# A change to a kernel

A Trainium2 kernel in raw Bass. Each change is traced through the code before it is run; then its result is given, and at the end why.

## The inputs

The reference program's inputs, by name, type and shape:

~~~text
x: float32 [8, 512, 256]
ctx_1024: float32 [8, 512, 256]
L0_attn_w_qkv: float32 [256, 768]
L0_attn_w_proj: float32 [256, 256]
L0_xattn_Wq: float32 [256, 256]
L0_xattn_bq: float32 [256]
L0_xattn_Wk: float32 [256, 256]
L0_xattn_bk: float32 [256]
L0_xattn_Wv: float32 [256, 256]
L0_xattn_bv: float32 [256]
L0_xattn_Wo: float32 [256, 256]
L0_xattn_bo: float32 [256]
L0_ffn_wqkv: float32 [2, 256, 1536]
L0_ffn_q_scale: float32 [2, 64]
L0_ffn_k_scale: float32 [2, 64]
L0_ffn_wo: float32 [2, 512, 256]
L0_ffn_ln_g: float32 [2, 256]
L0_ffn_ln_b: float32 [2, 256]
L0_ffn_w1: float32 [2, 256, 1364]
L0_ffn_b1: float32 [2, 1364]
L0_ffn_w2: float32 [2, 682, 256]
L0_ffn_b2: float32 [2, 256]
~~~

## The kernel

This version passes the check below. Parts that the changes do not touch are left out, as marked.

~~~python
from contextlib import ExitStack
import numpy as np
import concourse.bass as bass
from concourse import mybir
F32 = mybir.dt.float32
F32R = mybir.dt.float32r
BF16 = mybir.dt.bfloat16
ALU = mybir.AluOpType
ACT = mybir.ActivationFunctionType
AX = mybir.AxisListType.X
P = 128
S = 512
D = 256
NB = 8
# ... lines 15 to 17 left out
def f(ap):
    return ap.bitcast(F32)
def head_stages():
    out, late, spare = [], [], []
    def misc(*stage):
        bank = spare.pop(0)
        spare.append(bank)
        out.append(stage + (bank,))
    def place(stages):
        now = late[:]
        late.clear()
        for s in now + stages:
# ... lines 30 to 33 left out
            if s[0] in ("rope2", "bias1"):
                late.append(("split",) + s[1:])
    for step in range(-1, NV + 2):
        a, b, p, o = step, step - 1, step + 1, step - 2
        has_a, has_b, has_p, has_o = 0 <= a < NV, 0 <= b < NV, p < NV, 0 <= o < NV
        if step == NV + 1:
            out.append(("load_qkv", 0))
        spare[:] = [7] if has_a and has_b else [7, 4, 5] if has_b else [7, 0, 2]
        at = [[] for _ in range(33)]
        if has_b:
            at[0].append(("maxtr", b, 1))
        if has_a:
            at[1].append(("val", a, 0))
            at[3].append(("val", a, 1))
            at[16].append(("maxrows", a, 0))
            at[18].append(("maxtr", a, 0))
            at[32].append(("maxrows", a, 1))
        if p == NB:
            at[3].append(("load_w", 1))
        if has_o:
# ... lines 54 to 62 stand in the diff
            at[4].append(("tr", p, 0))
            at[6].append(("tr", p, 1))
            if p >= NB:
                order = [("bias1", p, 0, 0), ("bias1", p, 0, 1), ("ctx", p), ("bias1", p, 1, 0), ("bias1", p, 1, 1)]
                slots = (8, 10, 12, 16, 22)
            else:
                order = [(n, p, qk, tile) for tile in range(2) for qk in range(2) for n in ("rope1", "rope2")]
                slots = (8, 10, 12, 14, 20, 21, 24, 25)
            for i, c in zip(slots, order):
                at[i].append(c)
            at[17].append(("stack", p, 0))
            if p >= NB:
                at[18].append(("add_bo", p))
            at[32].append(("stack", p, 1))
        for g in range(4):
            for k in range(4):
                for half in range(2):
                    if has_b:
                        out.append(("score", b, g, k, half))
# ... lines 82 to 93 left out
def window_stages(L, chores):
    out = []
    for n in range(-1, NU + 2):
        A, B, C, Q = n, n - 1, n - 2, n + 1
# ... lines 98 to 116 left out
    return out + [("barrier",)]
# ... lines 118 to 121 left out
def mlp_stages(L, chores):
# ... lines 123 to 143 left out
    return out + [("barrier",)]
def all_stages():
    qkv = [("split_qkv", 0, k) for k in range(10)]
    out = [("load_w", 0)] + head_stages() + [("barrier",), ("window_consts",), ("rot", 0)] + window_first(0) + qkv[:6] + [("load_mlp", 0)]
# ... lines 148 to 154 left out
def bank_turns(stages):
    turns, n, fills = {}, [0] * 8, [0] * 8
    def use(key, bank, counted=1):
# ... lines 158 to 160 left out
    for s in stages:
        kind, a = s[0], s[1:]
        if kind in ("tr", "rope1", "rope2", "bias1", "val", "maxtr", "inv", "scale", "proj", "amax"):
# ... lines 164 to 174 left out
        elif kind == "wscore":
            use(s, 4 + a[2] % 2)
        elif kind == "wpt":
            use(s, 6 + a[2] % 2)
        elif kind == "wpv" and a[2] == 3:
            use(("wo", a[0], a[1]), 3, 0)
        elif kind in ("wot", "wout"):
            use(s, 2)
        elif kind == "mtr":
            use(s, (6, 7)[a[2]])
        elif kind == "mup":
            if a[2] < 5:
                use(("gate",) + a, 2 * (a[2] % 2) + 1)
            use(s, 2 * (a[2] % 2))
        elif kind == "mdown":
            use(s, 4 + a[2] % 2)
    return turns
STAGES = all_stages()
# ... lines 193 to 201 stand in the diff
    [f"qkv_in{k}" for k in range(10)] + [f"mlp_in{k}" for k in range(14)] + ["qkv_hi", "qkv_lo", "mlp_hi", "mlp_lo"] +
    ["sq", "sumsq", "sumsq_max", "rnorm", "roped", "qk_normed", "qkt_hi", "negmax", "wpv", "recip", "o_hi"] +
    ["xs_zero", "xs_in0", "xs_in1", "mstats", "mmean", "mvar", "mrstd", "hn", "ht_hi", "ht_lo", "gate5", "u_hi", "u_lo", "y_in", "x_b2", "x_res",
     "fstats", "fmean", "fvar", "frstd", "fnormed", "out"]
)
def build(nc, t):
    with ExitStack() as ctx:
        sem = {n: ctx.enter_context(nc.semaphore("s_" + n)) for n in SEMS}
        PS = ctx.enter_context(nc.psum_tensor("PS", [P, 8, 512], F32))
        X = ctx.enter_context(nc.sbuf_tensor("X", [P, NB, 4, D], F32))
        ident = ctx.enter_context(nc.sbuf_tensor("ident", [P, P], F32))
        mhalf = ctx.enter_context(nc.sbuf_tensor("mhalf", [P, 16], F32))
        def aliases(*tensors):
            with ExitStack() as c:
                return [c.enter_context(nc.sbuf_tensor(*a)) for a in tensors]
        WQ0, WOF0 = aliases(("WQ0", [P, 2, 2, 1536], F32), ("WOF0", [P, 4, 2, D], F32))
# ... lines 218 to 226 stand in the diff
            PT = sb("PT", [P, 2, 4, S], F32)
            OT = sb("OT", [P, 2, S], F32)
            OC = sb("OC", [P, 2, S], F32)
            SM = sb("SM", [16, S], F32)
# ... lines 231 to 249 stand in the diff
        W10, W20 = aliases(("W10", [P, 2, 2, 1408], F32), ("W20", [P, 6, 2, D], F32))
        W1 = sb("W1", [P, 2, 2, 1408], F32R)
        W2 = sb("W2", [P, 6, 2, D], F32R)
        rot = sb("rot", [P, 4, 4, 64], F32)
        mask = sb("mask", [P, 2, 256], BF16)
        identbf = sb("identbf", [P, P], BF16)
        cols = sb("cols", [P, 2, 16], F32)
        b2 = sb("b2", [P, 2, D], F32)
        XS, HN, ST = aliases(("XS", [P, 2, 4, P], F32), ("HN", [P, 2, 4, D], F32), ("ST", [P, 2, 128], F32))
        XT = sb("XT", [P, 2, 2, 2, S + 2], F32R)
        qks = sb("qks", [P, 2, 4, 64], F32)
        mk = sb("mk", [P, 256], F32)
        with ExitStack() as c3:
            sb = lambda n, s, d: c3.enter_context(nc.sbuf_tensor(n, s, d))
            qT = sb("qT", [P, 2, 4, 2, P], F32R)
            kT = sb("kT", [P, 4, 2, S], F32R)
            V = sb("V", [P, 4, S], F32)
            SQ = sb("SQ", [P, 2, S], F32)
# ... lines 268 to 277 left out
        sb = lambda n, s, d: ctx.enter_context(nc.sbuf_tensor(n, s, d))
# ... lines 279 to 284 left out
        LNF = sb("LNF", [P, 2, 64], F32)
# ... lines 286 to 298 left out
        def drains(*stage):
            return sem[f"drained{TURNS[stage][0]}"]
        def n_xhi(vb, i):
            return 2 * vb + i + 1 if vb < NB else 2 * NB + 4 * (vb - NB) + i + 1
        def n_split(vb, qk, tile):
            return 4 * vb + (2 * tile + qk if vb < NB else 2 * qk + tile) + 1
        barriers = {}
        def barrier(e):
            k = barriers[e] = barriers.get(e, 0) + 1
            e.drain().then_inc(sem["barrier"], 1)
            e.wait_ge(sem["barrier"], 5 * k)
# ... lines 310 to 334 left out
        def tensor(pe):
            def tr(vb, half, bank):
                if vb < NB:
                    if vb == 0:
                        pe.wait_ge(sem["ident"], 16)
# ... lines 340 to 345 left out
                m.then_inc(fills("tr", vb, half), 1)
# ... lines 347 to 351 left out
            def weights_ready(kind, j):
                pe.wait_ge(sem["w_lo"], 8 * kind + 2 * j + 2)
            def rope1(vb, qk, tile, bank):
                pe.wait_ge(*drained("tr", vb, 0))
                pe.wait_ge(*drained("tr", vb, 1))
                weights_ready(0, qk)
                vacant(pe, "rope1", vb, qk, tile)
                project(vb, qk, tile, qk, bank).then_inc(fills("rope1", vb, qk, tile), 1)
            def rope2(vb, qk, tile, bank):
                pe.wait_ge(sem["w_rot"], 2 * qk + 2)
                vacant(pe, "rope2", vb, qk, tile)
                project(vb, qk, tile, 3 + qk, bank).then_inc(fills("rope2", vb, qk, tile), 1)
            def bias1(vb, qk, tile, bank):
                if qk:
                    pe.wait_ge(sem["ctx_lo"], 2 * (vb - NB) + 2)
                else:
                    pe.wait_ge(*drained("tr", vb, 0))
                    pe.wait_ge(*drained("tr", vb, 1))
                weights_ready(1, qk)
                vacant(pe, "bias1", vb, qk, tile)
                project(vb, qk, tile, qk, bank).then_inc(fills("bias1", vb, qk, tile), 1)
            def val(vb, half, bank):
                weights_ready(int(vb >= NB), 2)
                vacant(pe, "val", vb, half)
                for i in range(2):
                    tok = slice((2 * half + i) * P, (2 * half + i + 1) * P)
                    for kc in range(2):
                        m = terms(PS[:, bank, i * D:(i + 1) * D], (xT[:, kc, 0, tok], xT[:, kc, 1, tok]),
# ... lines 380 to 409 stand in the diff
                    if vb == 0:
                        pe.wait_ge(sem["zero6"], 1)
                        pe.wait_ge(sem["ones_v"], 1)
                    pe.wait_ge(*drained("val", vb, 0))
                    pe.wait_ge(*drained("val", vb, 1))
                pe.wait_ge(*drained("score", vb, g, kt, 0))
                pe.wait_ge(*drained("score", vb, g, kt, 1))
                if kt == 0 and (vb or g):
                    pe.wait_ge(sem["ot"], 4 * vb + g)
                for hh in range(4):
                    m = pe.matmul(PS[32 * hh:32 * hh + 17, 6, :], VP[:, vb % 2, kt, 4 * g + hh, :], PT[:, kt % 2, hh, :],
                                  start=kt == 0, stop=kt == 3)
                m.then_inc(sem["pv"], 1)
            def inv(vb, bank):
                pe.wait_ge(sem["oc0"], 160 * (vb + 1))
                pe.wait_ge(sem["oc1"], 160 * (vb + 1))
                vacant(pe, "inv", vb)
                for i in range(4):
                    m = pe.transpose(PS[:, bank, 16 * i:16 * i + 16], SM[:, i * P:(i + 1) * P], ident[0:16, 0:16])
                m.then_inc(fills("inv", vb), 1)
            def scale(vb, tile, bank):
                pe.wait_ge(sem["recip_rows"], vb + 1)
                vacant(pe, "scale", vb, tile)
# ... lines 433 to 435 left out
                m.then_inc(fills("scale", vb, tile), 1)
            def proj(vb, half, bank):
# ... lines 438 to 446 left out
                m.then_inc(fills("proj", vb, half), 1)
# ... lines 448 to 478 left out
            def wscore(L, u, hp):
# ... lines 480 to 490 left out
                for x, y in ((0, 0), (0, 1), (1, 0)):
                    for h in range(2):
                        hh = window_heads(hp)[h]
                        rows = slice(64 * (hh % 2), 64 * (hh % 2) + 64)
# ... lines 495 to 563 left out
            does = dict(tr=tr, rope1=rope1, rope2=rope2, bias1=bias1, val=val, amax=amax, maxtr=maxtr, score=score, pv=pv, inv=inv,
                        scale=scale, proj=proj, wtr=wtr, wqk=wqk, wval=wval, wqkt=wqkt, wscore=wscore, wpt=wpt, wpv=wpv, wot=wot,
                        wout=wout, mtr=mtr, mup=mup, mdown=mdown, barrier=lambda: barrier(pe))
            for s in STAGES:
                if s[0] in does:
                    does[s[0]](*s[1:])
        def scalar(act):
            def load_w(kind):
                for j in range(4):
                    for kc in range(2):
                        raw, hi, _ = weight_source(kind, j, kc)
                        act.wait_ge(sem[f"w_in{2 * j + kc}"], 16 * (kind + 1))
                        act.copy(hi, raw).then_inc(sem["w_hi"], 1)
            def tr(vb, half, bank):
                act.wait_ge(*filled("tr", vb, half))
                if vb and half == 0:
                    act.wait_ge(*filled("val", vb - 1, 1))
                act.copy(xT[:, half, 0], PS[:, bank, :]).then_inc(sem["x_hi"], 1)
            def ctx(vb):
                act.wait_ge(sem["ctx_in"], 16 * (vb - NB + 1))
                act.wait_ge(*filled("bias1", vb, 0, 1))
# ... lines 585 to 591 stand in the diff
                    act.wait_ge(sem[f"heads{2 if qk else tile}"], 16 * n)
            def rope2(vb, qk, tile, bank):
                act.wait_ge(sem["rope_sum"], n_split(vb, qk, tile))
                heads_free(vb, qk, tile)
                first_part(vb, qk, tile)
            def bias1(vb, qk, tile, bank):
# ... lines 598 to 612 stand in the diff
                if vb == 0:
                    act.wait_ge(sem["ones_v"], 1)
                if vb >= 2 and half == 0:
                    act.wait_ge(sem["pv"], 16 * (vb - 1))
                act.wait_ge(*filled("val", vb, half))
                src = PS[:, bank, :].rearrange("p (t h d) -> p t h d", t=2, d=16)
                for i in range(2):
                    m = act.copy(VP[:, vb % 2, 2 * half + i, :, 0:16], src[:, i])
                m.then_inc(drains("val", vb, half), 1)
# ... lines 622 to 630 stand in the diff
                if i >= 2:
                    act.wait_ge(sem["pv"], i - 1)
                act.activation(PT[:, kt % 2, 2 * p:2 * p + 2], PS[:, 2 * p:2 * p + 2, :], ACT.Exp).then_inc(drains("score", vb, g, kt, p), 1)
            def pv(vb, g, kt):
                if kt < 3:
                    return
                act.wait_ge(sem["pv"], 16 * vb + 4 * g + 4)
                if vb or g >= 2:
                    act.wait_ge(sem[f"oc{g % 2}"], 80 * (2 * vb + g // 2))
                act.copy(OT[:, g % 2], PS[:, 6, :]).then_inc(sem["ot"], 1)
            def inv(vb, bank):
                act.wait_ge(*drained("inv", vb))
                if vb:
                    act.wait_ge(*filled("scale", vb - 1, 1))
                if NB <= vb + 2 < NV:
                    act.wait_ge(sem["ctx_lo"], 2 * (vb + 2 - NB) + 2)
                act.copy(RCX[:], RCT[:].unsqueeze(2).broadcast_to([P, 64, 16])).then_inc(sem["recip_rows"], 1)
            def scale(vb, tile, bank):
                act.wait_ge(*drained("scale", vb, tile))
                if vb and tile == 0:
                    act.wait_ge(*filled("proj", vb - 1, 1))
                act.copy(OCr[:, tile, 0], OC[:, tile]).then_inc(sem["oc_hi"], 1)
            def split_qkv(L, k):
                hi, _, raw, _ = qkv_source(k)
                act.wait_ge(sem[f"qkv_in{k}"], 16 * (L + 1))
                act.copy(hi, raw).then_inc(sem["qkv_hi"], 1)
            def split_mlp(L, k):
                hi, _, raw, _ = mlp_source(k)
                act.wait_ge(sem[f"mlp_in{k}"], 16 * (L + 1))
                act.copy(hi, raw).then_inc(sem["mlp_hi"], 1)
            def wtr(L, b, half):
# ... lines 662 to 666 left out
                act.copy(XT[:, b % 2, half, 0, half:half + S], PS[:, 2, :]).then_inc(sem["xt_hi"], 1)
# ... lines 668 to 673 left out
            def wval(L, u):
# ... lines 675 to 677 left out
                act.copy(V[:, u % 4], PS[:, 0, :]).then_inc(drains("wval", L, u), 1)
            def wqkt(L, u, part):
# ... lines 680 to 688 left out
                act.copy(dst, PS[:, 2 - part, :].rearrange("p (c t) -> p c t", t=P)).then_inc(sem["qkt_hi"], 1)
            def wscore(L, u, hp):
# ... lines 691 to 701 left out
                m.then_inc(drains("wscore", L, u, hp), 1)
            def wpt(L, u, hp):
                bank = TURNS["wpt", L, u, hp][0]
                src = PS[:, bank, :].rearrange("p (h j q) -> p h j q", h=2, j=2)
                dst = PTB[:, hp].rearrange("p (h j) q -> p h j q", h=2)
                if u % 4 == 0:
                    src, dst = src[:, :, 1], dst[:, :, 1]
# ... lines 709 to 711 left out
                act.copy(dst, src).then_inc(drains("wpt", L, u, hp), 1)
            def wot(L, u):
# ... lines 714 to 716 left out
                act.copy(OTr[:, 0], PS[:, 2, :].rearrange("p (c t) -> p c t", t=P)).then_inc(sem["o_hi"], 1)
            def mtr(L, b, half):
# ... lines 719 to 721 left out
                act.copy(HT[:, b % 2, half, 0], TT[:]).then_inc(sem["ht_hi"], 1)
            def mup(L, b, c):
                q, n = c % 2, P if c < 5 else 64
                turn = 6 * (NB * L + b) + c
                if c < 5:
                    act.wait_ge(*filled("gate", L, b, c))
                    gate, bias, done = PS[:, 2 * q + 1, :], cols[:, L, 5 + c:6 + c], drains("gate", L, b, c)
                else:
                    act.wait_ge(*filled("mup", L, b, c))
                    gate, bias, done = PS[64:P, 2 * q, :], cols[64:P, L, 10:11], sem["gate5"]
                if c >= 2:
                    act.wait_ge(*drained("mup", L, b, c - 2))
                elif b:
                    act.wait_ge(*drained("mup", L, b - 1, c + 4))
                act.activation(G[0:n, q], gate, ACT.Gelu, bias=bias).then_inc(done, 1)
                act.wait_ge(*drained("mup", L, b, c))
# ... lines 738 to 744 stand in the diff
                if s[0] in does:
                    does[s[0]](*s[1:])
# ... lines 747 to 762 stand in the diff
            def ctx(vb):
                for kc in range(2):
                    dve.wait_ge(sem["x_hi"], n_xhi(vb, 2 + kc))
                    dve.tensor_tensor(xT[:, kc, 1], cst[:, kc], f(xT[:, kc, 0]), ALU.subtract).then_inc(sem["ctx_lo"], 1)
            def rope1(vb, qk, tile, bank):
                if vb == 0 and qk == 0 and tile == 0:
# ... lines 769 to 775 stand in the diff
                dve.wait_ge(*filled("rope2", vb, qk, tile))
                dve.scalar_tensor_tensor(out=TM[:, qk, 1], in0=PS[:, bank, :], scalar=1.0 if qk else 0.25, in1=tab[:, 1],
                                         op0=ALU.mult, op1=ALU.mult).then_inc(drains("rope2", vb, qk, tile), 1)
            def val(vb, half, bank):
                if vb < NB:
                    return
                if vb == NB:
                    dve.wait_ge(sem["bvo"], 16)
                if half == 0:
                    dve.wait_ge(sem["pv"], 16 * (vb - 1))
                dve.wait_ge(*filled("val", vb, half))
                src = PS[:, bank, :].rearrange("p (t h d) -> p t h d", t=2, d=16)
                for i in range(2):
                    m = dve.tensor_tensor(VP[:, vb % 2, 2 * half + i, :, 0:16], src[:, i], bb[:, 0].rearrange("p (h d) -> p h d", d=16), ALU.add)
                m.then_inc(drains("val", vb, half), 1)
            def amax(vb, h, qt, bank):
# ... lines 792 to 811 stand in the diff
                    dve.wait_ge(sem["recip_rows"], vb)
                dve.reciprocal(RCT[:], PS[:, bank, 0:64]).then_inc(drains("inv", vb), 1)
            def scale(vb, tile, bank):
                dve.wait_ge(*filled("scale", vb, tile))
                dve.tensor_tensor(OC[:, tile], OC[:, tile], PS[:, bank, :], ALU.mult).then_inc(drains("scale", vb, tile), 1)
            def proj(vb, half, bank):
# ... lines 818 to 820 left out
                T = LNT[:, half]
                dve.wait_ge(*filled("proj", vb, half))
                if cross:
                    dve.wait_ge(sem["x_bo"], vb - NB + 1)
                dve.tensor_tensor(xx, PS[:, bank, :].rearrange("p (t d) -> p t d", t=2), xx, ALU.add).then_inc(drains("proj", vb, half), 1)
                dve.wait_ge(*drained("proj", vb, half))
                for i in range(2):
                    dve.bn_stats(T[:, 6 * i:6 * i + 6], X[:, b, 2 * half + i]).then_inc(sem["stats"], 1)
# ... lines 829 to 832 left out
            def norm(vb, half):
                if vb < NV - 1:
                    return
                b, T = vb % NB, LNT[:, half]
# ... lines 837 to 841 left out
            def window_consts():
# ... lines 843 to 845 left out
                dve.tensor_copy(identbf[:], ident[:]).then_inc(sem["mask"], 1)
# ... lines 847 to 852 left out
            def split_qkv(L, k):
                if L == 0:
                    hi, lo, raw, _ = qkv_source(k)
                    dve.wait_ge(sem["qkv_hi"], k + 1)
                    dve.tensor_tensor(lo, raw, f(hi), ALU.subtract).then_inc(sem["qkv_lo"], 1)
# ... lines 858 to 861 left out
            def wtr(L, b, half):
                dve.wait_ge(sem["xt_hi"], 2 * (NB * L + b) + half + 1)
                hi, lo = (XT[:, b % 2, half, k, half:half + S] for k in range(2))
                dve.tensor_tensor(lo, PS[:, 2, :], f(hi), ALU.subtract).then_inc(drains("wtr", L, b, half), 1)
            def wqk(L, u, part):
# ... lines 867 to 879 left out
                m.then_inc(drains("wqk", L, u, part), 1)
# ... lines 881 to 887 left out
            def wqkt(L, u, part):
                dve.wait_ge(sem["qkt_hi"], 2 * (NU * L + u) + part + 1)
                hi, lo = (qT[:, u % 2, :, k] if part == 0 else kT[:, :, k, (u % 4) * P:(u % 4 + 1) * P] for k in range(2))
# ... lines 891 to 914 left out
            def wot(L, u):
                dve.wait_ge(sem["o_hi"], NU * L + u + 1)
                dve.tensor_tensor(OTr[:, 1], PS[:, 2, :].rearrange("p (c t) -> p c t", t=P), f(OTr[:, 0]), ALU.subtract).then_inc(
                    drains("wot", L, u), 1)
            def wout(L, u):
# ... lines 920 to 923 left out
                dve.tensor_tensor(X[:, b, i], PS[:, 2, 0:D], X[:, b, i], ALU.add).then_inc(drains("wout", L, u), 1)
# ... lines 925 to 927 left out
            def mstat(L, b):
                s, n = b % 2, 8 * (NB * L + b)
                T = ST[:, s]
# ... lines 931 to 934 left out
                for i in range(4):
                    dve.bn_stats(T[:, 12 * i:12 * i + 6], X[:, b, i, 0:P]).then_inc(sem["mstats"], 1)
                    dve.bn_stats(T[:, 12 * i + 6:12 * i + 12], XS[:, s, i]).then_inc(sem["mstats"], 1)
# ... lines 938 to 941 left out
            def mnorm(L, b):
                s = b % 2
                T = ST[:, s]
# ... lines 945 to 952 left out
            def mtr(L, b, half):
# ... lines 954 to 959 left out
                dve.tensor_scalar(TT[:], PS[:, bank, :], cols[:, L, 12 + half:13 + half], cols[:, L, 14 + half:15 + half],
                                  ALU.mult, ALU.add).then_inc(drains("mtr", L, b, half), 1)
            def mup(L, b, c):
# ... lines 963 to 971 left out
                dve.scalar_tensor_tensor(out=U[0:n, q], in0=PS[0:n, 2 * q, :], scalar=cols[0:n, L, w:w + 1], in1=G[0:n, q],
                                         op0=ALU.add, op1=ALU.mult).then_inc(drains("mup", L, b, c), 1)
            def mdown(L, b, i):
# ... lines 975 to 978 left out
                dve.tensor_tensor(X[:, b, i], PS[:, bank, 0:D], X[:, b, i], ALU.add).then_inc(drains("mdown", L, b, i), 1)
                if L == 1 and i % 2:
                    T, n = LNF[:, i // 2], 2 * b + i // 2
                    dve.wait_ge(*drained("mdown", L, b, i - 1))
                    dve.wait_ge(*drained("mdown", L, b, i))
                    for k in range(2):
                        dve.bn_stats(T[:, 6 * k:6 * k + 6], X[:, b, i - 1 + k]).then_inc(sem["fstats"], 1)
                    for k in range(2):
                        dve.wait_ge(sem["fstats"], 2 * n + k + 1)
                        m = dve.bn_aggr(T[:, 32 + 2 * k:34 + 2 * k], T[:, 6 * k:6 * k + 6])
                    m.then_inc(sem["fmean"], 1)
                    dve.wait_ge(sem["frstd"], n + 1)
                    for k in range(2):
# ... lines 992 to 998 stand in the diff
            for s in STAGES:
                if s[0] in does:
                    does[s[0]](*s[1:])
        def gpsimd(pool):
            def load_w(kind):
                if kind == 0:
                    pool.memset(mhalf[:], -0.5).then_inc(sem["minus_half"], 1)
                    pool.memset(VP[:], 1.0).then_inc(sem["ones_v"], 1)
                    for j in range(2):
                        for kc in range(2):
                            pool.wait_ge(sem["w_lo"], 2 * j + kc + 1)
                            for hl in range(2):
                                s2 = W[:, kc, hl, j].rearrange("p (n two) -> p n two", two=2)
                                d2 = W[:, kc, hl, 3 + j].rearrange("p (n two) -> p n two", two=2)
# ... lines 1013 to 1033 stand in the diff
            def proj(vb, half, bank):
                T, n = LNT[:, half], 2 * vb + half + 1
                if n == 1:
                    pool.wait_ge(sem["minus_half"], 1)
                pool.wait_ge(sem["mean_var"], n)
                var = T[:, 32:36].rearrange("p (n s) -> p n s", s=2)[:, :, 1]
                pool.tensor_scalar(T[:, 48:50], var, 1e-5, None, ALU.add).then_inc(sem["var_eps"], 1)
                pool.wait_ge(sem["var_eps"], n)
                pool.tensor_tensor(T[:, 48:50], T[:, 48:50], mhalf[:, 0:2], ALU.pow).then_inc(sem["rstd"], 1)
            def norm(vb, half):
                b, T = vb % NB, LNT[:, half]
                if vb < NV - 1:
                    pool.wait_ge(sem["rstd"], 2 * vb + half + 1)
                    for i in range(2):
                        x = X[:, b, 2 * half + i]
                        m = pool.tensor_scalar(x, x, T[:, 32 + 2 * i:33 + 2 * i], T[:, 48 + i:49 + i], ALU.subtract, ALU.mult)
# ... lines 1050 to 1056 left out
            def add_bo(vb):
                if vb == NB:
                    pool.wait_ge(sem["bvo"], 16)
                pool.wait_ge(*filled("tr", vb, 1))
# ... lines 1061 to 1063 left out
            def split_qkv(L, k):
                if L:
                    hi, lo, raw, _ = qkv_source(k)
                    pool.wait_ge(sem["qkv_hi"], 10 + k + 1)
                    pool.tensor_tensor(lo, raw, f(hi), ALU.subtract).then_inc(sem["qkv_lo"], 1)
            def split_mlp(L, k):
                hi, lo, raw, _ = mlp_source(k)
                pool.wait_ge(sem["mlp_hi"], 14 * L + k + 1)
                pool.tensor_tensor(lo, raw, f(hi), ALU.subtract).then_inc(sem["mlp_lo"], 1)
# ... lines 1073 to 1082 left out
            def mstat(L, b):
                n = NB * L + b + 1
                T = ST[:, b % 2]
                pool.wait_ge(sem["mmean"], n)
                var = T[:, 64:72].rearrange("p (n s) -> p n s", s=2)[:, :, 1]
                pool.tensor_scalar(T[:, 80:84], var, 1e-5, None, ALU.add).then_inc(sem["mvar"], 1)
                pool.wait_ge(sem["mvar"], n)
                pool.tensor_tensor(T[:, 80:84], T[:, 80:84], mhalf[:, 0:4], ALU.pow).then_inc(sem["mrstd"], 1)
            def mtr(L, b, half):
                n = 2 * (NB * L + b) + half + 1
                pool.wait_ge(sem["ht_hi"], n)
                pool.tensor_tensor(HT[:, b % 2, half, 1], TT[:], f(HT[:, b % 2, half, 0]), ALU.subtract).then_inc(sem["ht_lo"], 1)
            def mup(L, b, c):
                n = P if c < 5 else 64
                pool.wait_ge(sem["u_hi"], 6 * (NB * L + b) + c + 1)
                pool.tensor_tensor(UR[0:n, b % 2, c, 1], U[0:n, c % 2], f(UR[0:n, b % 2, c, 0]), ALU.subtract).then_inc(sem["u_lo"], 1)
# ... lines 1099 to 1113 left out
            def mdown(L, b, i):
                if L == 1 and i % 2:
                    T, n = LNF[:, i // 2], 2 * b + i // 2 + 1
                    var = T[:, 32:36].rearrange("p (n s) -> p n s", s=2)[:, :, 1]
                    pool.wait_ge(sem["fmean"], n)
                    pool.tensor_scalar(T[:, 48:50], var, 1e-5, None, ALU.add).then_inc(sem["fvar"], 1)
                    pool.wait_ge(sem["fvar"], n)
                    pool.tensor_tensor(T[:, 48:50], T[:, 48:50], mhalf[:, 0:2], ALU.pow).then_inc(sem["frstd"], 1)
# ... lines 1122 to 1128 stand in the diff
                if s[0] in does:
                    does[s[0]](*s[1:])
        def sync(sp):
            def load_x(b):
                sp.dma_start(X[:, b], t["x"][b].rearrange("(t p) d -> p t d", p=P)).then_inc(sem[f"x_in{b}"], 16)
            def load_w(kind):
# ... lines 1135 to 1140 stand in the diff
                    for kc in range(2):
                        raw = weight_source(kind, j, kc)[0]
                        sp.dma_start(raw, t[f"{'sx'[kind]}_{name}"][kc * P:(kc + 1) * P, :]).then_inc(sem[f"w_in{2 * j + kc}"], 16)
# ... lines 1144 to 1152 stand in the diff
                if b:
                    sp.wait_ge(sem["ctx_lo"], 2 * b)
# ... lines 1155 to 1179 stand in the diff
                o, tile = g % 2, g // 2
                sp.wait_ge(sem["ot"], 4 * vb + g + 1)
                if vb:
                    sp.wait_ge(sem["oc_lo"], 2 * (vb - 1) + tile + 1)
                    sp.wait_ge(*filled("inv", vb - 1))
                for hh in range(4):
                    h = 4 * g + hh
                    sp.dma_start(OC[16 * (h % 8):16 * (h % 8) + 16, tile], OT[32 * hh:32 * hh + 16, o]).then_inc(sem[f"oc{o}"], 16)
                sp.dma_start(SM[4 * g:4 * g + 4], OT[16:P:32, o]).then_inc(sem[f"oc{o}"], 16)
            def load_qkv(L):
                if L == 0:
                    sp.wait_ge(*filled("score", NV - 1, 3, 3, 1))
                for k in range(10):
                    _, _, raw, src = qkv_source(k)
                    sp.dma_start(raw, src(L)).then_inc(sem[f"qkv_in{k}"], 16)
            def load_mlp(L):
                for k in range(14):
                    _, _, raw, src = mlp_source(k)
                    sp.dma_start(raw, src(L)).then_inc(sem[f"mlp_in{k}"], 16)
# ... lines 1199 to 1206 left out
            def mshift(L, b):
# ... lines 1208 to 1213 left out
                sp.dma_start(XS[1:P, s], X[0:P - 1, b, :, P:D]).then_inc(sem[f"xs_in{s}"], 16)
                sp.dma_start(XS[0:1, s, 1:4], X[P - 1:P, b, 0:3, P:D]).then_inc(sem[f"xs_in{s}"], 16)
# ... lines 1216 to 1220 left out
            does = dict(load_w=load_w, load_ctx=load_ctx, split=split, stack=stack, maxtr=maxtr, pv=pv, load_qkv=load_qkv,
                        load_mlp=load_mlp, window_consts=window_consts, rot=rotations, mshift=mshift, mres=mres,
                        barrier=lambda: barrier(sp))
# ... lines 1224 to 1233 left out
def constants():
    n = np.arange(S, dtype=np.float32)
    inv = (1.0 / np.power(np.float32(10000.0), np.arange(0, 16, 2, dtype=np.float32) / np.float32(16))).astype(np.float32)
    fr = n[:, None] * inv[None, :]
    sin, cos = np.sin(fr), np.cos(fr)
    tab = np.zeros((P, 2, S), np.float32)
    for r in range(P):
        tab[r, 0], tab[r, 1] = cos[:, r % 16 // 2], sin[:, r % 16 // 2]
    hi = np.arange(0, 64, 2, dtype=np.float32)
    inv = (np.float32(1.0) / np.power(np.float32(10000.0), hi / np.float32(64))).astype(np.float32)
    fr = n[:, None] * inv[None, :]
    base = (hi + np.float32(0.4 * 64)) / np.float32(1.4 * 64)
    scale = np.power(base[None, :], ((n - 256) / np.float32(64))[:, None]).astype(np.float32)
# ... lines 1247 to 1254 left out
def layout(inputs, NB=8):
# ... lines 1256 to 1269 left out
    qk = np.stack([qs, sw(qs), ks, sw(ks)], 1)
# ... lines 1271 to 1281 left out
    w2 = np.zeros((2, 768, D), np.float32)
# ... lines 1283 to 1286 left out
    a["f_b2"] = c(np.broadcast_to(i["L0_ffn_b2"][None], (P, 2, D)))
    return a
def kernel(**inputs):
    import concourse.bacc as bacc
    from concourse.bass_utils import run_bass_kernel_spmd
    arrays = layout(inputs)
    nc = bacc.Bacc("TRN2", target_bir_lowering=False, num_devices=1)
# ... lines 1294 to 1300 stand in the diff
~~~

## The check

Each version is built for the chip and then run in the instruction-level simulator with its race detector on. The run must end, and the outputs must be finite and agree with the reference within bounds. A version can fail by a data race, a semaphore race, a deadlock, NaN or inf, wrong values, a read of memory that it has not written, or a refusal by the build. The simulator fills memory that was never written with NaN and refuses most reads of bytes that still belong to an earlier tile.

## Change 1, to the kernel above

~~~diff
--- before.py
+++ after.py
@@ -54,9 +54,6 @@
             order = [("inv", o), ("scale", o, 0), ("scale", o, 1), ("proj", o, 0), ("norm", o, 0), ("proj", o, 1), ("norm", o, 1)]
             for i, c in zip((2, 5, 7, 11, 13, 15, 17), order):
                 at[i].append(c)
-        if step == -1:
-            for i in range(4):
-                at[18 + 4 * i].append(("ones", i))
         if has_p:
             if p >= NB:
                 at[8].append(("load_ctx", p))
@@ -193,9 +190,9 @@
 TURNS = bank_turns(STAGES)
 SEMS = (
     [f"filled{k}" for k in range(8)] + [f"drained{k}" for k in range(8)] +
-    ["ident", "minus_half", "ones_v", "ones_k", "identb", "zero6", "tab", "bq", "bvo", "barrier"] +
+    ["ident", "minus_half", "ones_v", "ones", "ones_k", "zero6", "tab", "bq", "bvo", "barrier"] +
     [f"x_in{b}" for b in range(NB)] + [f"w_in{k}" for k in range(8)] + [f"x2_out{b}" for b in range(NB)] +
-    ["w_hi", "w_lo", "w_rot", "x_hi", "ctx_in", "ctx_lo", "rope_sum", "part0", "rest0", "part1", "part2", "max_parts", "negmax_in", "pv",
+    ["w_hi", "w_lo", "w_rot", "x_hi", "ctx_in", "ctx_lo", "rope_sum", "heads_hi", "heads_lo", "max_parts", "negmax_in", "pv",
      "ot", "oc0", "oc1", "recip_rows", "oc_hi", "oc_lo", "stats", "mean_var", "var_eps", "rstd", "normed", "normed_last", "x_bo"] +
     [f"heads{k}" for k in range(3)] + [f"stack{s}{t}" for s in range(2) for t in range(2)] +
     ["mask_in", "qks_in", "rot_in", "rot", "mask", "cols_in", "b2_in", "xt_zero", "xt_hi"] +
@@ -218,9 +215,9 @@
         WQ, WOF = aliases(("WQ", [P, 2, 2, 1536], F32R), ("WOF", [P, 4, 2, D], F32R))
         with ExitStack() as c1:
             sb = lambda n, s, d: c1.enter_context(nc.sbuf_tensor(n, s, d))
-            QS = sb("QS", [P, 2, 16, S], BF16)
-            KS = sb("KS", [P, 2, 16, S], BF16)
-            HL = sb("HL", [P, 3, 3, S], BF16)
+            QS = sb("QS", [P, 2, 8, S], F32R)
+            KS = sb("KS", [P, 2, 8, S], F32R)
+            HL = sb("HL", [P, 3, 2, S], F32R)
             xT = sb("xT", [P, 2, 2, S], F32R)
             cst = sb("cst", [P, 2, S], F32)
             VP = sb("VP", [P, 2, 4, 16, 17], F32)
@@ -231,19 +228,17 @@
             OCr = sb("OCr", [P, 2, 2, S], F32R)
             TM = sb("TM", [P, 2, 2, S], F32)
             MX = sb("MX", [P, 2, 4, 16], F32)
-            MB = sb("MB", [P, 2, 4, 3, 8], BF16)
-            MR = sb("MR", [P, 4, 8], F32)
-            identb = sb("identb", [P, P], BF16)
-            NM = sb("NM", [24, S], BF16)
+            MB = sb("MB", [P, 2, 4, 2, 2, 4], F32R)
+            NM = sb("NM", [16, S], F32R)
             W0, WO0 = aliases(("W0", [P, 2, 2, 5, D], F32), ("WO0", [P, 2, 2, 2, D], F32))
             W = sb("W", [P, 2, 2, 5, D], F32R)
             WO = sb("WO", [P, 2, 2, 2, D], F32R)
+            bb = W0[:, 0, 0, 3:5]
             LNT = sb("LNT", [P, 2, 64], F32)
             tab = sb("tab", [P, 2, S], F32)
             RCX = cst[:].rearrange("p k (n d) -> p (k n) d", d=16)
             RCT = sb("RCT", [P, 64], F32)
             bq = sb("bq", [P, 4], F32)
-            bb = sb("bb", [P, 2, D], F32)
         c2 = ctx
         sb = lambda n, s, d: c2.enter_context(nc.sbuf_tensor(n, s, d))
         sb("room", [P, 8192], F32)
@@ -380,30 +375,27 @@
                                   (W[:, kc, 0, 2], W[:, kc, 1, 2]), pe, kc == 0, kc == 1)
                 m.then_inc(fills("val", vb, half), 1)
             def amax(vb, h, qt, bank):
-                s = vb % 2
+                s, rows = vb % 2, slice(64 * (h % 2), 64 * (h % 2) + 48)
                 pe.wait_ge(sem[f"stack{s}{h // 8}"], 192 * (vb // 2 + 1))
                 vacant(pe, "amax", vb, h, qt)
-                pe.matmul(PS[:, bank, :], QS[0:96, s, h, qt * P:(qt + 1) * P], KS[0:96, s, h, :],
+                pe.matmul(PS[:, bank, :], QS[rows, s, h // 2, qt * P:(qt + 1) * P], KS[rows, s, h // 2, :],
                           start=True, stop=True).then_inc(fills("amax", vb, h, qt), 1)
             def maxtr(vb, half, bank):
-                if vb == 0 and half == 0:
-                    pe.wait_ge(sem["identb"], 1)
-                pe.wait_ge(sem["max_parts"], 4 * (2 * vb + half + 1))
+                pe.wait_ge(sem["max_parts"], 2 * (2 * vb + half + 1))
                 vacant(pe, "maxtr", vb, half)
-                out = PS[:, bank, :].bitcast(BF16)
                 for qt in range(4):
-                    m = pe.transpose(out[0:24, qt * P:(qt + 1) * P], MB[:, half, qt].rearrange("p a h -> p (a h)"), identb[:])
+                    m = pe.transpose(PS[0:16, bank, qt * P:(qt + 1) * P], f(MB[:, half, qt]).rearrange("p r a n -> p (r a n)"), ident[:])
                 m.then_inc(fills("maxtr", vb, half), 1)
             def score(vb, g, kt, p):
                 s = vb % 2
                 if vb == 0 and g == 0 and kt == 0:
                     pe.wait_ge(sem[f"drained{2 * p + 1}"], 16)
-                    pe.wait_ge(sem["ones_k"], 4)
+                    pe.wait_ge(sem["ones_k"], 64)
                 vacant(pe, "score", vb, g, kt, p)
-                pe.wait_ge(sem["negmax_in"], 16 * (2 * vb + g // 2 + 1))
+                pe.wait_ge(sem["negmax_in"], 32 * (2 * vb + g // 2 + 1))
                 for par in range(2):
-                    h = 4 * g + 2 * p + par
-                    m = pe.matmul(PS[:, 2 * p + par, :], KS[0:99, s, h, kt * P:(kt + 1) * P], QS[0:99, s, h, :], start=True, stop=True)
+                    rows, pair = slice(64 * par, 64 * par + 50), 2 * g + p
+                    m = pe.matmul(PS[:, 2 * p + par, :], KS[rows, s, pair, kt * P:(kt + 1) * P], QS[rows, s, pair, :], start=True, stop=True)
                 m.then_inc(fills("score", vb, g, kt, p), 1)
             def pv(vb, g, kt):
                 if g == 0 and kt == 0:
@@ -585,7 +577,7 @@
                 for kc in range(2):
                     act.copy(xT[:, kc, 0], cst[:, kc]).then_inc(sem["x_hi"], 1)
             def first_part(vb, qk, tile):
-                act.copy(HL[:, 2 if qk else tile, 0], TM[:, tile if vb >= NB else qk, 0]).then_inc(sem["part0"], 1)
+                act.copy(HL[:, 2 if qk else tile, 0], TM[:, tile if vb >= NB else qk, 0]).then_inc(sem["heads_hi"], 1)
             def heads_free(vb, qk, tile):
                 n = 2 * vb + tile if qk else vb
                 if n:
@@ -598,15 +590,12 @@
                 if vb == NB:
                     act.wait_ge(sem["bq"], 16)
                 act.wait_ge(*filled("bias1", vb, qk, tile))
-                act.wait_ge(sem["part2"], n_split(vb, qk, tile) - 2)
+                act.wait_ge(sem["heads_lo"], n_split(vb, qk, tile) - 2)
                 act.activation(TM[:, tile, 0], PS[:, bank, :], ACT.Identity,
                                bias=bq[:, 2 * qk + tile:2 * qk + tile + 1]).then_inc(drains("bias1", vb, qk, tile), 1)
                 act.wait_ge(*drained("bias1", vb, qk, tile))
                 heads_free(vb, qk, tile)
                 first_part(vb, qk, tile)
-            def split(vb, qk, tile):
-                act.wait_ge(sem["rest0"], n_split(vb, qk, tile))
-                act.copy(HL[:, 2 if qk else tile, 1], TM[:, tile if vb >= NB else qk, 1]).then_inc(sem["part1"], 1)
             def val(vb, half, bank):
                 if vb >= NB:
                     return
@@ -622,9 +611,10 @@
             def maxtr(vb, half, bank):
                 act.wait_ge(*filled("maxtr", vb, half))
                 if vb or half:
-                    act.wait_ge(sem["negmax_in"], 16 * (2 * vb + half))
-                out = PS[:, bank, :].bitcast(BF16)
-                act.activation(NM[:], out[0:24, 0:S], ACT.Copy, scale=-1.0).then_inc(drains("maxtr", vb, half), 1)
+                    act.wait_ge(sem["negmax_in"], 32 * (2 * vb + half))
+                else:
+                    act.wait_ge(sem["ones_k"], 64)
+                act.activation(NM[:], PS[0:16, bank, :], ACT.Copy, scale=-1.0).then_inc(drains("maxtr", vb, half), 1)
             def score(vb, g, kt, p):
                 act.wait_ge(*filled("score", vb, g, kt, p))
                 i = 16 * vb + 4 * g + kt
@@ -738,7 +728,7 @@
                 if b >= 2 and c == 0:
                     act.wait_ge(*filled("mdown", L, b - 2, 3))
                 act.copy(UR[0:n, b % 2, c, 0], U[0:n, q]).then_inc(sem["u_hi"], 1)
-            does = dict(load_w=load_w, tr=tr, ctx=ctx, rope2=rope2, bias1=bias1, split=split, val=val, maxtr=maxtr, score=score, pv=pv,
+            does = dict(load_w=load_w, tr=tr, ctx=ctx, rope2=rope2, bias1=bias1, val=val, maxtr=maxtr, score=score, pv=pv,
                         inv=inv, scale=scale, split_qkv=split_qkv, split_mlp=split_mlp, wtr=wtr, wqk=wqk, wval=wval, wqkt=wqkt,
                         wscore=wscore, wpt=wpt, wot=wot, mtr=mtr, mup=mup, barrier=lambda: barrier(act))
             for s in STAGES:
@@ -747,16 +737,13 @@
         def vector(dve):
             def load_w(kind):
                 if kind == 0:
-                    dve.wait_ge(sem["ident"], 16)
-                    dve.tensor_copy(identb[:], ident[:]).then_inc(sem["identb"], 1)
+                    dve.memset(f(NM[:]), 1.0).then_inc(sem["ones"], 1)
                     dve.memset(PS[:, 6, :], 0.0).then_inc(sem["zero6"], 1)
                 for j in range(4):
                     for kc in range(2):
                         raw, hi, lo = weight_source(kind, j, kc)
                         dve.wait_ge(sem["w_hi"], 8 * kind + 2 * j + kc + 1)
                         dve.tensor_tensor(lo, raw, f(hi), ALU.subtract).then_inc(sem["w_lo"], 1)
-            def ones(i):
-                dve.memset(KS[96:P, i // 2, 8 * (i % 2):8 * (i % 2) + 8], 1.0).then_inc(sem["ones_k"], 1)
             def tr(vb, half, bank):
                 dve.wait_ge(sem["x_hi"], n_xhi(vb, half))
                 dve.tensor_tensor(xT[:, half, 1], PS[:, bank, :], f(xT[:, half, 0]), ALU.subtract).then_inc(drains("tr", vb, half), 1)
@@ -769,7 +756,7 @@
                     dve.wait_ge(sem["tab"], 16)
                 dve.wait_ge(*filled("rope1", vb, qk, tile))
                 if n_split(vb, qk, tile) > 2:
-                    dve.wait_ge(sem["part2"], n_split(vb, qk, tile) - 2)
+                    dve.wait_ge(sem["heads_lo"], n_split(vb, qk, tile) - 2)
                 dve.scalar_tensor_tensor(out=TM[:, qk, 0], in0=PS[:, bank, :], scalar=1.0 if qk else 0.25, in1=tab[:, 0],
                                          op0=ALU.mult, op1=ALU.mult).then_inc(drains("rope1", vb, qk, tile), 1)
             def rope2(vb, qk, tile, bank):
@@ -792,20 +779,15 @@
                 dve.wait_ge(*filled("amax", vb, h, qt))
                 dve.tensor_reduce(MX[:, vb % 2, qt, h:h + 1], PS[:, bank, :], AX, ALU.max).then_inc(drains("amax", vb, h, qt), 1)
             def maxrows(vb, half):
-                src = MX[:, vb % 2, :, 8 * half:8 * half + 8]
-                part = [MB[:, half, :, k] for k in range(3)]
-                n = 4 * (2 * vb + half)
+                src = MX[:, vb % 2, :, 8 * half:8 * half + 8].rearrange("p q (n r) -> p q r n", r=2)
+                hi, lo = (MB[:, half, :, :, k] for k in range(2))
                 for h in range(8 * half + 4, 8 * half + 8):
                     dve.wait_ge(*drained("amax", vb, h, 3))
                 if vb:
                     dve.wait_ge(*filled("maxtr", vb - 1, half))
-                dve.tensor_copy(part[0], src).then_inc(sem["max_parts"], 1)
-                dve.wait_ge(sem["max_parts"], n + 1)
-                dve.tensor_tensor(MR[:], src, part[0], ALU.subtract).then_inc(sem["max_parts"], 1)
-                dve.wait_ge(sem["max_parts"], n + 2)
-                dve.tensor_copy(part[1], MR[:]).then_inc(sem["max_parts"], 1)
-                dve.wait_ge(sem["max_parts"], n + 3)
-                dve.tensor_tensor(part[2], MR[:], part[1], ALU.subtract).then_inc(sem["max_parts"], 1)
+                dve.tensor_copy(hi, src).then_inc(sem["max_parts"], 1)
+                dve.wait_ge(sem["max_parts"], 2 * (2 * vb + half) + 1)
+                dve.tensor_tensor(lo, src, f(hi), ALU.subtract).then_inc(sem["max_parts"], 1)
             def inv(vb, bank):
                 dve.wait_ge(*filled("inv", vb))
                 if vb:
@@ -992,7 +974,7 @@
                         x = X[:, b, i - 1 + k]
                         m = dve.tensor_scalar(x, x, T[:, 32 + 2 * k:33 + 2 * k], T[:, 48 + k:49 + k], ALU.subtract, ALU.mult)
                     m.then_inc(sem["fnormed"], 1)
-            does = dict(load_w=load_w, ones=ones, tr=tr, ctx=ctx, rope1=rope1, rope2=rope2, val=val, amax=amax, maxrows=maxrows, inv=inv,
+            does = dict(load_w=load_w, tr=tr, ctx=ctx, rope1=rope1, rope2=rope2, val=val, amax=amax, maxrows=maxrows, inv=inv,
                         scale=scale, proj=proj, norm=norm, window_consts=window_consts, rot=rotations, split_qkv=split_qkv, wzero=wzero,
                         wtr=wtr, wqk=wqk, wrope=wrope, wqkt=wqkt, wscore=wscore, wpv=wpv, wot=wot, wout=wout, mzero=mzero, mstat=mstat,
                         mnorm=mnorm, mtr=mtr, mup=mup, mdown=mdown, barrier=lambda: barrier(dve))
@@ -1013,21 +995,17 @@
                                 pool.tensor_scalar(d2[:, :, 0], f(s2[:, :, 1]), -1.0, None, ALU.mult)
                                 m = pool.tensor_copy(d2[:, :, 1], f(s2[:, :, 0]))
                             m.then_inc(sem["w_rot"], 1)
-            def rest0(vb, qk, tile):
-                tm = tile if vb >= NB else qk
-                pool.wait_ge(sem["part0"], n_split(vb, qk, tile))
-                pool.tensor_tensor(TM[:, tm, 1], TM[:, tm, 0], HL[:, 2 if qk else tile, 0], ALU.subtract).then_inc(sem["rest0"], 1)
+            def second_part(vb, qk, tile):
+                hb = 2 if qk else tile
+                pool.wait_ge(sem["heads_hi"], n_split(vb, qk, tile))
+                pool.tensor_tensor(HL[:, hb, 1], TM[:, tile if vb >= NB else qk, 0], f(HL[:, hb, 0]), ALU.subtract).then_inc(sem["heads_lo"], 1)
             def rope2(vb, qk, tile, bank):
                 pool.wait_ge(*drained("rope1", vb, qk, tile))
                 pool.wait_ge(*drained("rope2", vb, qk, tile))
                 pool.tensor_tensor(TM[:, qk, 0], TM[:, qk, 0], TM[:, qk, 1], ALU.add).then_inc(sem["rope_sum"], 1)
-                rest0(vb, qk, tile)
+                second_part(vb, qk, tile)
             def bias1(vb, qk, tile, bank):
-                rest0(vb, qk, tile)
-            def split(vb, qk, tile):
-                tm, hb = tile if vb >= NB else qk, 2 if qk else tile
-                pool.wait_ge(sem["part1"], n_split(vb, qk, tile))
-                pool.tensor_tensor(HL[:, hb, 2], TM[:, tm, 1], HL[:, hb, 1], ALU.subtract).then_inc(sem["part2"], 1)
+                second_part(vb, qk, tile)
             def scale(vb, tile, bank):
                 pool.wait_ge(sem["oc_hi"], 2 * vb + tile + 1)
                 pool.tensor_tensor(OCr[:, tile, 1], OC[:, tile], f(OCr[:, tile, 0]), ALU.subtract).then_inc(sem["oc_lo"], 1)
@@ -1122,7 +1100,7 @@
                     pool.wait_ge(sem["fnormed"], n)
                     pool.dma_start(t["out"][b, (i - 1) * P:(i + 1) * P].rearrange("(t p) d -> p t d", p=P),
                                    X[:, b, i - 1:i + 1]).then_inc(sem["out"], 16)
-            does = dict(load_w=load_w, rope2=rope2, bias1=bias1, split=split, scale=scale, proj=proj, norm=norm, add_bo=add_bo,
+            does = dict(load_w=load_w, rope2=rope2, bias1=bias1, scale=scale, proj=proj, norm=norm, add_bo=add_bo,
                         split_qkv=split_qkv, split_mlp=split_mlp, wrope=wrope, mstat=mstat, mtr=mtr, mup=mup, mres=mres, mdown=mdown,
                         barrier=lambda: barrier(pool))
             for s in STAGES:
@@ -1135,6 +1113,10 @@
                 if kind == 0:
                     sp.dma_start(ident[:], t["c_ident"]).then_inc(sem["ident"], 16)
                     load_x(0)
+                    sp.wait_ge(sem["ones"], 1)
+                    for s in range(2):
+                        for r in (48, 112):
+                            sp.dma_start(f(KS[r:r + 2, s]), f(NM[:])).then_inc(sem["ones_k"], 16)
                 else:
                     sp.wait_ge(*filled("val", NB - 1, 1))
                 for j, name in enumerate("qkvo"):
@@ -1144,9 +1126,10 @@
                 if kind == 0:
                     sp.dma_start(tab[:], t["c_tab"]).then_inc(sem["tab"], 16)
                     sp.dma_start(bq[:], t["xbqk"]).then_inc(sem["bq"], 16)
-                    sp.dma_start(bb[:], t["xbvo"]).then_inc(sem["bvo"], 16)
                     for b in range(1, NB):
                         load_x(b)
+                else:
+                    sp.dma_start(bb, t["xbvo"]).then_inc(sem["bvo"], 16)
             def load_ctx(vb):
                 b = vb - NB
                 sp.wait_ge(*filled("scale", vb - 3, 1))
@@ -1155,25 +1138,28 @@
                 sp.dma_start(cst[:], t["ctxT"][:, b * S:(b + 1) * S].rearrange("(k p) s -> p k s", p=P)).then_inc(sem["ctx_in"], 16)
             def split(vb, qk, tile):
                 s, hb = vb % 2, 2 if qk else tile
-                sp.wait_ge(sem["part2"], n_split(vb, qk, tile))
+                sp.wait_ge(sem["heads_lo"], n_split(vb, qk, tile))
                 if vb >= 2:
                     sp.wait_ge(sem[f"stack{s}{tile}"], 192 * (vb // 2))
-                sp.dma_start(t["hs"][s, 2 * qk + tile], HL[:, hb]).then_inc(sem[f"heads{hb}"], 16)
+                sp.dma_start(t["hs"][s, 2 * qk + tile], f(HL[:, hb])).then_inc(sem[f"heads{hb}"], 16)
             def stack(vb, tile):
                 s = vb % 2
                 sp.wait_ge(sem[f"heads{tile}"], 16 * (vb + 1))
                 sp.wait_ge(sem["heads2"], 16 * (2 * vb + tile + 1))
                 if vb >= 2:
                     sp.wait_ge(*filled("score", vb - 2, 2 * tile + 1, 3, 1))
-                for qk, T, parts in ((0, QS, (0, 0, 0, 1, 1, 2)), (1, KS, (0, 1, 2, 0, 1, 0))):
-                    v = t["hs"][s, 2 * qk + tile].rearrange("(h d) a t -> a d h t", d=16)
+                for qk, T, parts in ((0, QS, (0, 0, 1)), (1, KS, (0, 1, 0))):
+                    v = t["hs"][s, 2 * qk + tile].rearrange("(n r d) a t -> r a d n t", r=2, d=16)
                     for k, a in enumerate(parts):
-                        sp.dma_start(T[16 * k:16 * k + 16, s, 8 * tile:8 * tile + 8], v[a]).then_inc(sem[f"stack{s}{tile}"], 16)
+                        for r in range(2):
+                            row = 64 * r + 16 * k
+                            sp.dma_start(f(T[row:row + 16, s, 4 * tile:4 * tile + 4]), v[r, a]).then_inc(sem[f"stack{s}{tile}"], 16)
             def maxtr(vb, half, bank):
                 sp.wait_ge(*drained("maxtr", vb, half))
                 if vb >= 2:
                     sp.wait_ge(*filled("score", vb - 2, 2 * half + 1, 3, 1))
-                sp.dma_start(QS[96:99, vb % 2, 8 * half:8 * half + 8], NM[:]).then_inc(sem["negmax_in"], 16)
+                for r in range(2):
+                    sp.dma_start(f(QS[64 * r + 48:64 * r + 50, vb % 2, 4 * half:4 * half + 4]), f(NM[8 * r:8 * r + 8])).then_inc(sem["negmax_in"], 16)
             def pv(vb, g, kt):
                 if kt < 3:
                     return
@@ -1294,7 +1280,7 @@
     t = {k: nc.dram_tensor(k, a.shape, mybir.dt.from_np(a.dtype), kind="ExternalInput").ap() for k, a in arrays.items()}
     t["out"] = nc.dram_tensor("out", (8, S, D), F32, kind="ExternalOutput").ap()
     t["x2s"] = nc.dram_tensor("x2s", (8, P, 4, D), F32, kind="Internal").ap()
-    t["hs"] = nc.dram_tensor("hs", (2, 4, P, 3, S), BF16, kind="Internal").ap()
+    t["hs"] = nc.dram_tensor("hs", (2, 4, P, 2, S), F32, kind="Internal").ap()
     build(nc, t)
     r = run_bass_kernel_spmd(nc, [arrays], core_ids=[0])
     return r.results[0]["out"]
~~~

### Trace

1. Hunks in order.
 - The `ones` stages go.
 - SEMS gains `ones`, `heads_hi`, `heads_lo` and loses `identb`, `part0`, `rest0`, `part1`, `part2`.
 - QS and KS become [P,2,8,S] F32R, HL [P,3,2,S] F32R, MB [P,2,4,2,2,4] F32R, NM [16,S] F32R. MR and `identb` go, and `bb` becomes a view of W0.
 - PE `amax`, `maxtr` and `score` get new rows and counts.
 - ACT loses `split`, and its `maxtr` is rewritten.
 - DVE gets a memset of NM and a two-part `maxrows`.
 - Pool gets `second_part`.
 - SP gets the KS ones DMAs, a later `bb` load, and new `split`, `stack` and `maxtr`. `hs` becomes F32 with two parts.

2. Space. Does SBUF still fit? Bytes per partition in c1: QS 32768, KS 32768, HL 12288, xT 8192, cst 4096, VP 8704, PT 16384, OT 4096, OC 4096, SM 2048, OCr 8192, TM 8192, MX 512, MB 512, NM 2048, W 20480, WO 8192, LNT 512, tab 4096, RCT 256, bq 16 give 178448. With X 32768, ident 512 and mhalf 64 the total is 211792. The Trainium skill's SBUF page gives 224 − 16 = 208 KiB, or 212992. That leaves 1200 bytes, enough for small padding. The change adds 1792 net.

3. Overlay. WQ and WOF come from `aliases`, so c1 starts at their address. They take 24576 + 8192 = 32768 bytes, and QS is still exactly 2·8·512·4 = 32768. `load_qkv(0)` therefore overwrites only QS, after `filled("score", NV - 1, 3, 3, 1)`, when QS has had its last read.

4. `bb = W0[:, 0, 0, 3:5]` lies over W slots 3 and 4 of kc 0, hl 0, which hold rotated weights. Could the load hit them while in use? Their readers are `project(vb, qk, tile, 3 + qk, bank)` in `rope2`, which exists only for vb < NB. The last, vb = NB−1, is placed at step NB−2. SP waits `filled("val", NB - 1, 1)`, a PE stage of step NB−1, and matmuls complete in program order. Pool's writes of those slots precede through `w_rot`. Cross projections use slots 0 to 2. The raw slots of `weight_source` are left out; nothing printed puts them in 3 or 4.

5. Consumers of `bb`: DVE `val` and pool `add_bo` both wait `bvo` 16 at vb == NB. SP issues that load in `load_w(1)`, at[3] of step NB−1; `add_bo(NB)` is at[18] of that step. SP's wait there needs only PE `val(NB-1,1)`, listed just before. No cycle appears.

6. NM and the ones. DVE's first operation memsets NM and raises `ones`; SP waits 1, then issues 2·2 DMAs for `ones_k` = 64. Each source [16,S] has 8192 elements, matching [2,8,S], and the old negmax DMA used the same kind of regrouping. ACT overwrites NM first in `maxtr(0,0)`, after `ones_k` 64. PE `score` waits 64 too, before reading KS rows 48:50 and 112:114.

7. Removed waits. DVE no longer waits `ident` 16. Its later read is `window_consts`, after a barrier and after PE's own `ident` wait. The `identb` wait guarded only the removed tensor. The removed `split` waits (`rest0`, `part1`) guarded parts that no longer exist.

8. Heads chain for vb 0, qk 0, tile 0: n_split = 1. Pool adds and raises `rope_sum` to 1; ACT waits 1, writes HL[:,0,0], `heads_hi` = 1; pool waits 1, writes HL[:,0,1], `heads_lo` = 1; SP waits 1 and stores. Does DVE `rope1` at n = 3 overwrite TM early? It waits `heads_lo` 1, which follows both reads of TM[:,0,0]. DVE's `rope2` follows it in the queue, so TM[:,0,1] has also been consumed.

9. At NB = 8 the handover: `bias1(8,0,0)` has n = 33 and waits 31, which is qk 0 tile 1 of vb 7, the last user of TM[:,0]. Tile 1 has n = 34 and waits 32, qk 1 of vb 7. Then (8,1,0), n = 35, waits 33, which read TM[:,0]. HL reuse stays behind `heads_free`; pool inherits that order through `heads_hi`.

10. Stack. "(n r d) a t -> r a d n t" splits 128 into n 4, r 2, d 16; `v[r, a]` is [16,4,S], and so is `T[row:row+16, s, 4*tile:4*tile+4]`. Rows are 0–47 and 64–111. DMAs: 2·3·2 = 12, or 192 counts, matching `192 * (vb // 2 + 1)`. Parts (0,0,1) against (0,1,0) give hi·hi, hi·lo, lo·hi. Head 8·tile + 2n + r lands at pair 4·tile + n, parity r. `amax` reads pair h//2, rows 64(h%2). Score's h = 4g+2p+par gives pair 2g+p. They agree.

11. Row tiles. Could rows 0:50 and 64:114 collide in PSUM? The PSUM page forbids different row tiles in one bank at once. `score` writes par 0 to bank 2p and par 1 to 2p+1. Each `amax` goes through `vacant` before its bank is reused. Start partitions 0 and 64 are legal, and `wscore` already uses the pair.

12. Row maxima. `hi` is [P,4,2,4] and `src` is "p q (n r) -> p q r n", also [P,4,2,4]. That is three free dims, which the 3-D tensor_tensor layout holds. `max_parts` rises by 2: the first lo waits 1, PE waits 2; at (1,0) these are 5 and 6. `maxrows` waits the earlier `filled("maxtr", vb - 1, half)` before rewriting MB.

13. The transpose yields row 8r + 4a + n. `NM[8 * r:8 * r + 8]` is (a, n), so it fits QS rows 64r+48 + a, pair 4·half + n. Four F32 transposes fill 16 partitions by 512 columns, one bank, and ACT reads exactly that. `negmax_in` grows 32 per half: ACT waits 32(2vb+half) before rewriting NM, PE waits 32(2vb+half+1). Only full sums are waited on, and the next pair of DMAs cannot start before ACT's wait.

14. Types. QS and KS are filled by DMA through `f(...)` on the destination, from a source that is F32 too (`f(NM...)` or the F32 `hs`), so there is no cast on SP's queue. The data came from F32R writes (HL, NM), and 1.0 is exact. Would the build insist that an F32R matmul operand's writer itself be F32R? The Trainium skill does not say; no printed line shows such a check. The precision of hi and lo matches the scheme of the projections.

15. Uninitialised reads. Each `score` matmul takes 50 rows: 48 from `stack`, two from ones or negmax. Rows 50–63 and 114–127 are unread. `score` inherits the stack wait from the `amax` stages earlier on PE.

16. Weighing. No fault followed. The riskiest accesses are the `bb` load over live weight slots, closed by `sp.wait_ge(*filled("val", NB - 1, 1))`, and the matmul operands F32R written as F32, which no printed line refutes. SBUF room is small but positive. The forecast is a pass, with residual doubt on a build refusal.

Verdict before the run: it passes the check (chance of passing: 77 in 100).

### Result

The version passed the check. It also gave the right result on a Trainium2 chip.

## Why change 1 passed

A near version was refused by the build:

~~~text
AssertionError: ran out of SBUF while allocating tensor bb (dt.float32[128, 2, 256]); need 2048B, have 1040B (base=228304, top=229344)
  line 1283, in kernel: build(nc, t)
  line 241, in build: bb = sb("bb", [P, 2, D], F32)
  line 217, in <lambda>: sb = lambda n, s, d: c1.enter_context(nc.sbuf_tensor(n, s, d))
~~~

From that version to this one (the hunks that bear on the fault; 5 others are left out):

~~~diff
--- before.py
+++ after.py
@@ -234,4 +234,5 @@
             W = sb("W", [P, 2, 2, 5, D], F32R)
             WO = sb("WO", [P, 2, 2, 2, D], F32R)
+            bb = W0[:, 0, 0, 3:5]
             LNT = sb("LNT", [P, 2, 64], F32)
             tab = sb("tab", [P, 2, S], F32)
@@ -239,5 +240,4 @@
             RCT = sb("RCT", [P, 64], F32)
             bq = sb("bq", [P, 4], F32)
-            bb = sb("bb", [P, 2, D], F32)
         c2 = ctx
         sb = lambda n, s, d: c2.enter_context(nc.sbuf_tensor(n, s, d))
@@ -1127,7 +1127,8 @@
                     sp.dma_start(tab[:], t["c_tab"]).then_inc(sem["tab"], 16)
                     sp.dma_start(bq[:], t["xbqk"]).then_inc(sem["bq"], 16)
-                    sp.dma_start(bb[:], t["xbvo"]).then_inc(sem["bvo"], 16)
                     for b in range(1, NB):
                         load_x(b)
+                else:
+                    sp.dma_start(bb, t["xbvo"]).then_inc(sem["bvo"], 16)
             def load_ctx(vb):
                 b = vb - NB
~~~

The riskiest places are SBUF space and the new home of `bb`. The near version kept `bb = sb("bb", [P, 2, D], F32)` as the last allocation of `c1`. The message gives base 228304, top 229344, so 1040 bytes were free against the 2048 that `bb` needs. The enlarged buffers had used the rest.

This version drops that allocation for `bb = W0[:, 0, 0, 3:5]`, which adds no bytes, and moves its load to `load_w(1)`. The deciding rule, that a tensor must fit in the space left, comes from the message.

The alias is sound only once slots 3 and 4 are dead. They hold the rotated weights that `project(vb, qk, tile, 3 + qk, bank)` reads in `rope2`, which runs only for vb below NB. The last is issued at step NB−2. SP waits `sp.wait_ge(*filled("val", NB - 1, 1))`, a later PE matmul, before the load. The skill's TensorE page says matmuls complete in program order. Readers wait `bvo` 16 at vb == NB. An early load over those slots was not run.

The trace in hindsight. Step 4 decided it, with step 2 on space. False in step 2: "That leaves 1200 bytes". The message shows 1040 left with everything but `bb` placed: 228304 − 211792 is 16512, the 16384-byte scratch plus 128, and the top is 229344, which is 32 below 229376. The buffer sum 211792 and the growth 1792 recount correctly. The other numbers checked hold, among them 192, 64, 33 and 31, 5 and 6. Step 4 left the raw slots of `weight_source` open, and step 11 leans on `vacant`; both bodies are left out. The pass settles the build doubt of step 14 for this version, and the chip run was right too.

To carry over. When a change enlarges buffers and moves a small tensor into another's bytes, add the space in bytes against the allocator's own top, then find the last reader of the overlaid bytes and the wait that puts the new load after it.
